# A change to a kernel

A Trainium2 kernel in raw Bass. Each change is traced through the code before it is run; then its result is given, and at the end why.

## The inputs

The reference program's inputs, by name, type and shape:

~~~text
x: float32 [12500, 128]
src: int32 [412500]
dst: int32 [412500]
edge_attr_32: float32 [412500, 32]
edge_weight: float32 [412500]
L0_gnn_w_in: float32 [128, 64]
L0_gnn_b_in: float32 [64]
L0_gnn_w_f1: float32 [32, 64]
L0_gnn_b_f1: float32 [64]
L0_gnn_w_f2: float32 [64, 64]
L0_gnn_b_f2: float32 [64]
L0_gnn_w_o1: float32 [64, 128]
L0_gnn_b_o1: float32 [128]
L0_gnn_w_o2: float32 [128, 128]
L0_gnn_b_o2: float32 [128]
L1_gnn_W: float32 [128, 128]
L1_gnn_b: float32 [128]
L1_gnn_gamma: float32 [128]
L1_gnn_beta: float32 [128]
~~~

## The kernel

This version passes the check below. Parts that the changes do not touch are left out, as marked.

~~~python
from contextlib import ExitStack
import concourse.bass as bass
from concourse import mybir
F32 = mybir.dt.float32
BF16 = mybir.dt.bfloat16
I32 = mybir.dt.int32
U32 = mybir.dt.uint32
F16 = mybir.dt.float16
ALU = mybir.AluOpType
ACT = mybir.ActivationFunctionType
AX = mybir.AxisListType
P = 128
N, E = 12500, 412500
D, F, R = 128, 64, 32
J = 8
GE = J * P
G = -(-E // GE)
# ... lines 18 to 24 left out
NP, NC = 125, 100
# ... lines 26 to 33 left out
HI = -(-(N + 1) // P)
# ... lines 35 to 48 left out
NBK = HI
BT = 36
BROWS = BT * P
FULL = 3840
# ... lines 53 to 60 stand in the diff
HN = 13
HPADS = (HG * HN - G) * GE
# ... lines 63 to 66 left out
def over(eng, n, body):
    with eng.Fori(0, n // 2) as i:
# ... lines 69 to 78 left out
def staged(eng, n, stage):
    def near(g):
        return [(k, k % 2, k // 2) if 0 <= k < n else None for k in (g - 1, g, g + 1)]
    stage(*near(-1))
    stage(*near(0))
    with eng.Fori(0, (n - 3) // 2) as i:
        for g in (1, 2):
            stage(*[(2 * i + k, k % 2, i + k // 2) for k in (g - 1, g, g + 1)])
    for g in (n - 2, n - 1, n):
        stage(*near(g))
def staged_wide(eng, n, stage):
    def near(k):
        return {d: (k + d, (k + d) % 2, (k + d) // 2) if 0 <= k + d < n else None for d in range(-2, 4)}
# ... lines 92 to 103 left out
class Memory:
    def __init__(self, nc, ctx):
        def sb(name, shape, dt=F32):
            return ctx.enter_context(nc.sbuf_tensor(name, shape, dt))
        self.h_tab = nc.dram_tensor("h_tab", [NT, F], F32)
        self.h_parts = nc.dram_tensor("h_parts", [NT, 3 * F], BF16)
        self.y_tab = nc.dram_tensor("y_tab", [NT, D], F32)
        self.y_parts = nc.dram_tensor("y_parts", [NT, 3 * D], BF16)
# ... lines 112 to 117 stand in the diff
        self.dst_hl = nc.dram_tensor("dst_hl", [GC * P, 2, GE], BF16)
        self.deg_tab = nc.dram_tensor("deg_tab", [2, NT], F32)
        self.dinv_tab = nc.dram_tensor("dinv_tab", [N], F32)
# ... lines 121 to 130 left out
        self.big = sb("big", [P, BIG])
# ... lines 132 to 137 stand in the diff
        self.hb16 = self.big[:, 23792:25456].bitcast(BF16)
        self.work = self.big[:, 16128:16128 + WORK]
        at = 16128 + WORK
        def view(parts, width):
            nonlocal at
            at += width
            return self.big[0:parts, at - width:at]
# ... lines 145 to 159 left out
        at = 31232
        self.below = view(P, P)
        self.iota_w = view(P, P)
        self.bo2_s = view(NP, D)
        at = 32256
# ... lines 165 to 167 left out
        self.cnt = [self.big[:, a:a + 3136].bitcast(BF16).rearrange("l (h s) -> l h s", h=HALF) for a in (18816, 21952)]
# ... lines 169 to 176 left out
        self.turn = [self.big[:, 18816 + 2048 * t:20864 + 2048 * t] for t in range(4)]
# ... lines 178 to 184 left out
        self.scattered = [ctx.enter_context(nc.semaphore(f"rows_scattered{s}")) for s in range(2)]
# ... lines 186 to 189 left out
    per = NT * width // P // 3
# ... lines 191 to 202 left out
def setup_stages(nc, m, io):
    ps, work = m.ps, m.work
# ... lines 205 to 224 left out
    hot = m.arena[:, 8192:8192 + (HA + HB) * HG * J // 2].bitcast(BF16)
    hot_a = hot[:, 0:HA * HG * J].rearrange("p (g a j) -> p g a j", a=HA, j=J)
    hot_b = hot[:, HA * HG * J:].rearrange("p (g b j) -> p g b j", b=HB, j=J)
    twins = m.arena[:, 11056:12288].bitcast(BF16)
    fold = work[:, 5632:5632 + HA]
    fold_up = work[:, 5646:5646 + HA]
    own = work[:, 5660:5660 + J]
# ... lines 232 to 246 stand in the diff
    strays = m.spare[:, 8 + GC:8 + GC + 64].rearrange("p (n t k) -> p n t k", n=2, t=TILES)
# ... lines 248 to 260 left out
    with ExitStack() as ctx:
        def sem(name):
            sems.append(nc.alloc_semaphore(name="setup_" + name))
            return sems[-1]
# ... lines 265 to 282 left out
        s_count = sem("buckets_counted")
        s_fold, s_folded, s_broken = sem("fold_made"), sem("counts_folded"), sem("limits_broken")
# ... lines 285 to 310 left out
        def _(act):
# ... lines 312 to 334 left out
            def stage(before, here, after):
# ... lines 336 to 407 left out
        def _(pe):
# ... lines 409 to 458 left out
            def stage(before, here, after):
                if after:
                    turn_x(*after[:2])
                if here:
                    products(*here[:2])
                    if here[1] == 1:
                        count_digits(here[2])
# ... lines 466 to 474 stand in the diff
            nc.vector.memset(m.w1_s[:, :, :], 0.0)
# ... lines 476 to 484 left out
            nc.vector.memset(m.split[0:1, :], float(P)).then_inc(s_const, 1)
# ... lines 486 to 545 left out
            nc.vector.tensor_scalar(m.stat, m.hi16, float(BROWS), None, ALU.mult).then_inc(s_dig, 1)
            dve.wait_ge(s_own, 5)
            nc.vector.tensor_scalar(own, m.iota_w[:, 0:J], pid[:, 1:2], None, ALU.is_equal)
            nc.vector.tensor_scalar(fold_up, m.iota_w[:, 0:HA], pid[:, 2:3], None, ALU.is_equal).then_inc(s_own, 1)
            nc.vector.tensor_scalar(pid[:, 3:4], pid[:, 2:3], 1.0, None, ALU.subtract).then_inc(s_own, 1)
            dve.wait_ge(s_own, 7)
            nc.vector.scalar_tensor_tensor(fold, m.iota_w[:, 0:HA], pid[:, 3:4], fold_up, ALU.is_equal,
                                           ALU.subtract).then_inc(s_fold, 1)
            nc.vector.tensor_scalar(inner, pid[0:HA, 0:1], float(HA - 1), None, ALU.is_lt)
            nc.vector.tensor_scalar(extra, pid[0:HA, 0:1], float(HA - 1), float(HPADS), ALU.is_ge, ALU.mult).then_inc(s_fold, 1)
            dve.wait_ge(s_dig, 6)
            def count_buckets(t):
                nc.vector.tensor_tensor(diag, psB.rearrange("p (b j) -> p b j", b=HB),
                                        own[0:HA * J, :].unsqueeze(1).to_broadcast([HA * J, HB, J]), ALU.mult).then_inc(s_count, 1)
                dve.wait_ge(s_count, 2 * t + 1)
                nc.vector.tensor_reduce(per_b[:, HB * t:HB * t + HB], diag, AX.X, ALU.add).then_inc(s_count, 1)
# ... lines 562 to 571 stand in the diff
                for b in range(HB):
                    last = nc.vector.tensor_scalar(hot_b[:, :, b, :], m.hb16[:, cols].rearrange("p (g j) -> p g j", j=J), float(b), None, ALU.is_equal)
# ... lines 574 to 577 left out
            def mark_twins(n):
                d, part = n % (J - 1) + 1, slice(half * (n // (J - 1)), half * (n // (J - 1)) + half)
                same = twins[:, 0:half * (J - d)].rearrange("p (g j) -> p g j", g=half)
                dve.wait_ge(s_twin, 2 * n)
                nc.vector.tensor_tensor(same, hi_of[:, part, d:J], hi_of[:, part, 0:J - d], ALU.is_equal).then_inc(s_twin, 1)
                dve.wait_ge(s_twin, 2 * n + 1)
                nc.vector.tensor_tensor(rank_of[:, part, d:J], rank_of[:, part, d:J], same, ALU.add).then_inc(s_twin, 1)
# ... lines 585 to 613 left out
            nc.vector.scalar_tensor_tensor(b2_row, b2_mid, m.ident[0:3, 1:2], b2_row, ALU.mult, ALU.add).then_inc(s_b2, 1)
            dve.wait_ge(s_b2, 6)
            for j in range(J):
                nc.vector.scalar_tensor_tensor(m.b2_s[:, F * j:F * j + F], b2_low, m.ident[0:3, 2:3], b2_row,
                                               ALU.mult, ALU.add).then_inc(s_b2, 1)
# ... lines 619 to 621 left out
            nc.vector.tensor_scalar(work[:, 5950:5951], m.trash[:, 0:1], float(TRASH), None, ALU.subtract).then_inc(s_bc, 1)
# ... lines 623 to 626 left out
            nc.vector.tensor_tensor(low, start, lead, ALU.subtract).then_inc(s_bound, 1)
            nc.vector.tensor_tensor(high, psS[0:1, P:P + DENSE].rearrange("o (b g) -> o b g", g=GB), lead,
                                    ALU.subtract).then_inc(s_bound, 1)
            dve.wait_ge(s_bound, 2)
            nc.vector.tensor_scalar(bounds[:, 0:DENSE], bounds[:, 0:DENSE], 0.0, float(NT), ALU.is_lt, ALU.mult).then_inc(s_bound, 1)
            dve.wait_ge(s_bound, 3)
            nc.vector.tensor_reduce(limits[:, 0:1], bounds, AX.X, ALU.max)
# ... lines 634 to 651 stand in the diff
            dve.wait_ge(s_bound, 5)
            dve.wait_ge(s_split, 2 * NB + 2)
            nc.vector.tensor_scalar(m.negwin[:, :], m.base_bc[:, :], work[:, 5950:5951], -1.0, ALU.add, ALU.mult).then_inc(s_bc, 1)
            nc.vector.tensor_reduce(flag_f, limits, AX.X, ALU.max).then_inc(s_fl, 1)
            dve.wait_ge(s_fl, 1)
            nc.vector.tensor_scalar(m.flag_i[:, :], flag_f, float(P), None, ALU.is_lt).then_inc(s_fl, 1)
    return sems
def thirds(eng, body):
    with eng.Fori(0, NBK // 3) as i:
        for t in range(3):
# ... lines 662 to 667 stand in the diff
    nc.all_engine_barrier()
def filter_stages(nc, m, io):
    ps, work = m.ps, m.work
    def slots(at, width, n=2):
        return [work[:, at + width * s:at + width * s + width] for s in range(n)]
    attr = slots(0, J * R)
    weight = slots(512, J)
# ... lines 675 to 684 left out
    row = [v.bitcast(BF16).rearrange("p (j c) -> p j c", j=J) for v in slots(8176, J * MROW // 2)]
    far = work[:, 9728:10240].bitcast(BF16)
    tile_hot = m.spare[:, 0:NBK]
    prod = work[:, 10240:10240 + NBK * J].rearrange("p (h j) -> p h j", j=J)
    digit = work[:, 11024:11024 + NBK * J // 2].bitcast(BF16).rearrange("p (h j) -> p h j", j=J)
    lower = work[:, 11416:11544]
    sidx = [v.bitcast(U32) for v in slots(11544, J)]
# ... lines 692 to 705 stand in the diff
    e_log1p = work[:, 3088:3600]
    e_relu = work[:, 3600:4112]
    e_hid = slots(4112, 512)
    gidx = [v.bitcast(U32) for v in slots(11788, J)]
    grow = slots(5136, J * F)
    one_lo = work[:, 6160:6672].bitcast(BF16)
    one_hi = work[:, 6672:6672 + 396].bitcast(BF16)
    same = [v.bitcast(BF16) for v in slots(7136, J * P // 2)]
# ... lines 714 to 726 left out
    deg_hl = work[0:NHI, 8160:8160 + P]
# ... lines 728 to 733 stand in the diff
    ps_rank = ps[:, 4, 0:NBK]
    ps_attr = ps[:, 5, 0:2 * P]
    ps_dst = ps[:, 6:8, :].rearrange("p a b -> p (a b)")
    ps_bucket = [ps[:, t, 0:3 * F] for t in range(3)]
# ... lines 738 to 742 left out
    with ExitStack() as ctx:
        def sem(name):
            sems.append(nc.alloc_semaphore(name="filter_" + name))
            return sems[-1]
# ... lines 747 to 749 left out
        scattered = m.scattered
        attr_turned, attr_copied, hid_made, ln_made, hid_done = (
            sem("attr_turned"), sem("attr_copied"), sem("hid_made"), sem("ln_made"), sem("hid_done"))
        act_steps, window_turn = sem("act_steps"), sem("window_turn")
# ... lines 754 to 763 left out
        deg_turned, deg_added, gidx_done, pool_turn = (
            sem("deg_turned"), sem("deg_added"), sem("gidx_done"), sem("pool_turn"))
        digits, onehots, deg_counted, deg_stored = (
# ... lines 767 to 772 stand in the diff
        tabs_in, added_up, agg_put = sem("tables_in"), sem("tables_summed"), sem("agg_put")
        block = ctx.enter_context(nc.Block())
        def load_attr(sp, g, s, last):
            at = E - GE if last else g * GE
            sp.dma_start(attr[s], io["edge_attr"][bass.ds(at, GE), :].rearrange("(p j) r -> p (j r)", p=P)).then_inc(edges_in[s], 16)
        def load_weight(sp, g, s, last):
            at = E - GE if last else g * GE
            sp.dma_start(weight[s], io["edge_weight"][bass.ds(at, GE)].rearrange("(p j) -> p j", p=P)).then_inc(window_in[s], 16)
        def sync_windows(sp):
# ... lines 782 to 788 left out
            def turn(k, s):
                before = k - 1
                sp.wait_ge(dst_out, before)
                load_edges(k, s)
                sp.wait_ge(msg_done, before)
                sp.sem_inc(window_turn, 1)
                load_window(before, 1 - s)
            def zero_hole(b):
                sp.dma_start(hole_rows(m, b * BROWS + FULL), hole_zeros(m)).then_inc(holes_put, 16)
# ... lines 798 to 800 left out
            sp.dma_start(degrow.rearrange("o (n c) -> o n c", c=ZERO_COLS),
                         m.zeros[0:1, :].unsqueeze(1).to_broadcast([1, NT // ZERO_COLS, ZERO_COLS])).then_inc(deg_zeroed, 16)
            zero_hole(NBK - 2)
            with sp.Fori(0, NBK // 2 - 1) as i:
# ... lines 805 to 813 stand in the diff
            load_window(G - 2, 1)
# ... lines 815 to 818 left out
            sp.dma_start(m.deg_tab[1, :].rearrange("(h l) -> h l", l=P), m.zeros[0:NHI, 0:P]).then_inc(deg_stored, 16)
# ... lines 820 to 828 stand in the diff
                sp.dma_start(m.agg_sum[bass.ds(b * P, P), :], agg[t]).then_inc(agg_out[t], 16)
            def turn(b, t, i):
                if not isinstance(b, int):
                    sp.wait_ge(bucket_summed, b + 4)
# ... lines 833 to 840 stand in the diff
            for b in range((NBK - 3) // 3 * 3, NBK):
                if b + 3 < NBK:
# ... lines 843 to 848 stand in the diff
            def load_edges(g, s, last=False):
# ... lines 850 to 856 left out
            with sp.Fori(0, (G - 3) // 2) as i:
                for s in range(2):
# ... lines 859 to 862 left out
                    sp.sem_inc(window_turn, 1)
# ... lines 864 to 895 left out
        def pe_windows(pe):
# ... lines 897 to 935 left out
            def degrees(g, s):
                pe.wait_ge(deg_added, free(g))
                pe.matmul(ps_deg, count[s], m.ident[:, :], start=True, stop=True).then_inc(deg_turned, 1)
# ... lines 939 to 945 stand in the diff
                    hidden(after[0])
                if here:
                    prefix(here[0])
                    rows(*here)
                    filters(*here[:2])
                    degrees(*here[:2])
                    totals(here[0])
# ... lines 953 to 956 left out
            pe.sem_inc(deg_turned, 2)
# ... lines 958 to 969 stand in the diff
            def hidden(g, s, turn):
# ... lines 971 to 1011 left out
            def stage(before, here, after):
                if after:
                    hidden(*after)
                if here:
                    degrees(*here)
                    filters(*here[:2])
                if after:
                    spread_src(*after[:2])
                if before:
                    add_rows(*before[:2])
# ... lines 1022 to 1047 left out
        def act_windows(act):
# ... lines 1049 to 1052 left out
            def pick_rows(g, s):
# ... lines 1054 to 1059 left out
                nc.scalar.activation(pick[s], far, ACT.Relu, bias=1.0, scale=-1.0, accum_out=count[s]).then_inc(pick_done, 1)
            def stage(before, here, after):
                if after:
                    g = after[0]
                    act.wait_ge(attr_turned, ready(g, 0))
                    act.wait_ge(hid_made, free(g))
                    nc.scalar.copy(attrT, ps_attr).then_inc(attr_copied, 1)
                if before:
                    g, s, turn = before
                    act.wait_ge(msg_done, ready(g, 1))
                    act.wait_ge(scattered[s], 128 * turn + 16 * PUT)
                    nc.scalar.copy(row[s][:, :, 0:F], msg.rearrange("p (j f) -> p j f", j=J)).then_inc(high_done, 1)
                if after:
                    act_log1p(act, after[0], log1p, relu, 0)
                if before:
                    g, s, _ = before
                    act.wait_ge(rest_done, ready(g, 0))
                    nc.scalar.copy(row[s][:, :, F:2 * F], msg.rearrange("p (j f) -> p j f", j=J)).then_inc(mid_done, 1)
                if after:
# ... lines 1079 to 1089 stand in the diff
            act.sem_inc(sum_copied, 1)
            def stage(before, here, after):
                if after:
                    g = after[0]
                    act.wait_ge(attr_turned, ready(g, 0))
                    act.wait_ge(hid_made, free(g))
                    nc.scalar.copy(e_attrT, e_ps_attr).then_inc(attr_copied, 1)
                if before:
                    g, s, _ = before
                    act.wait_ge(msg_done, ready(g, 1))
                    act.wait_ge(sum_made, free(g))
                    nc.scalar.copy(parts[s][:, 0:J * F], e_msg).then_inc(high_done, 1)
                if after:
                    act_log1p(act, after[0], e_log1p, e_relu, 0)
                if before:
                    g, s, _ = before
                    act.wait_ge(rest_done, ready(g, 0))
                    nc.scalar.copy(parts[s][:, J * F:2 * J * F], e_msg).then_inc(mid_done, 1)
                if after:
                    act_log1p(act, after[0], e_log1p, e_relu, 1)
                if before:
                    g, s, _ = before
                    act.wait_ge(sum_made, ready(g, 2))
                    for k in range(K):
                        act.wait_ge(m.agg_added[k], 32 * g + ZEROED - 32)
                    nc.scalar.copy(summed[s], e_ps_sum).then_inc(sum_copied, 1)
# ... lines 1116 to 1136 left out
        def dve_windows(dve):
# ... lines 1138 to 1156 left out
            def ranks(g, s):
                dve.wait_ge(prefix_made, ready(g, 0))
                nc.vector.tensor_tensor(prod, hot, ps_rank.unsqueeze(2).to_broadcast([P, NBK, J]), ALU.mult).then_inc(rank_mul, 1)
                dve.wait_ge(rank_mul, ready(g, 0))
                nc.vector.tensor_reduce(rank[s], prod.rearrange("p h j -> p j h"), AX.X, ALU.add).then_inc(rank_done, 1)
            def rest(g, s):
                dve.wait_ge(high_done, ready(g, 0))
                nc.vector.tensor_tensor(msg.rearrange("p (j f) -> p j f", j=J), msg.rearrange("p (j f) -> p j f", j=J),
                                        row[s][:, :, 0:F], ALU.subtract).then_inc(rest_done, 1)
            def low(g, s):
# ... lines 1167 to 1169 left out
                nc.vector.tensor_tensor(row[s][:, :, 2 * F:3 * F], msg.rearrange("p (j f) -> p j f", j=J), row[s][:, :, F:2 * F],
                                        ALU.subtract).then_inc(low_done, 1)
# ... lines 1172 to 1174 left out
            def degrees(g):
                base = dve.value_load(m.base_i[0:1, bass.ds(g, 1)], min_val=0, max_val=N)
                dve.wait_ge(deg_turned, ready(g, 2))
# ... lines 1178 to 1188 stand in the diff
                if here:
                    ranks(*here[:2])
                if before:
                    low(*before[:2])
# ... lines 1193 to 1212 stand in the diff
            dve.wait_ge(srcT_done, 1)
            dve.sem_inc(same_done, 1)
            def hots(g, s):
# ... lines 1216 to 1262 left out
            def stage(before, here, after):
                if before:
                    message(*before)
                if here:
                    matches(*here, range(0, J // 2))
                if before:
                    rest(*before[:2])
                if here:
                    matches(*here, range(J // 2, J))
                if before:
                    low(*before[:2])
                    places(*before[:2])
                if after:
                    indices(*after[:2])
                    dve_hidden(dve, after[0], e_hid[after[1]], e_relu, e_log1p)
                    hots(*after[:2])
# ... lines 1279 to 1294 left out
        def pool_windows(pool):
# ... lines 1296 to 1298 left out
            def scatter(g, s, turn):
                pool.wait_ge(idx_done, ready(g, 0))
                pool.wait_ge(low_done, ready(g, 1))
                pool.sem_inc(pool_turn, 1)
                for j in range(J):
                    nc.gpsimd.indirect_dma_start(
                        out=m.msg_tab[:, :], out_offset=bass.IndirectOffsetOnAxis(ap=sidx[s][:, j:j + 1], axis=0),
                        in_=row[s][:, j, :], in_offset=None).then_inc(scattered[s], 16)
# ... lines 1307 to 1309 left out
            pool.wait_ge(holes_put, 16 * (NBK - 1))
            with pool.Fori(EARLY * HG // 2, G // 2) as i:
# ... lines 1312 to 1314 left out
            def fold(b, t, i):
                pool.wait_ge(sums_out, b + 4)
                pool.sem_inc(pool_turn, 1)
# ... lines 1318 to 1323 stand in the diff
            thirds(pool, fold)
        def pool_general(pool):
            for k in range(K):
                zero_table(pool, m.agg_tab[k], F, m.zeros, m.agg_added[k])
            def gather(g, s, turn):
                pool.wait_ge(gidx_done, ready(g, 0))
                if not isinstance(g, int):
                    pool.wait_ge(msg_done, g)
                pool.sem_inc(pool_turn, 1)
# ... lines 1333 to 1379 left out
        self.steps, self.waited, self.rooted, self.normed = sem("ln_steps"), sem("ln_waited"), sem("ln_rooted"), sem("ln_normed")
# ... lines 1381 to 1418 left out
def node_update(nc, m, io):
    ps, work = m.ps, m.work
# ... lines 1421 to 1435 left out
    with ExitStack() as ctx:
        def sem(name):
            return ctx.enter_context(nc.semaphore(name))
# ... lines 1439 to 1453 left out
        def _(sp):
# ... lines 1455 to 1471 left out
            def stage(at):
                if at[3] and not (isinstance(at[3][0], int) and at[3][0] < 2):
                    g, s, _ = at[3]
                    sp.wait_ge(agg_turned, free(g))
                    load(g, s)
                if at[-2]:
                    store_parts(*at[-2][:2])
                if at[-1]:
                    store_x(*at[-1][:2])
# ... lines 1481 to 1487 left out
        def _(pool):
# ... lines 1489 to 1504 left out
            def stage(at):
                if at[1]:
                    add_bias(at[1][0])
                if at[-2]:
                    split_y(*at[-2][:2])
            staged_wide(pool, NB, stage)
        @block.tensor
        def _(pe):
# ... lines 1513 to 1554 left out
            def stage(at):
                if at[1]:
                    turn_agg(*at[1])
                if at[-2]:
                    turn_y(*at[-2][:2])
                if at[-1]:
                    turn_x(*at[-1][:2])
                if at[0]:
                    output(*at[0][:2])
                if at[1]:
                    hidden(at[1][0])
                if at[-1]:
                    times_w(at[-1][0])
            staged_wide(pe, NB, stage)
        @block.scalar
        def _(act):
# ... lines 1571 to 1619 left out
            def stage(at):
                if at[1]:
                    copy_agg(at[1][0])
                if at[-2]:
                    mid_part(*at[-2][:2])
                if at[-1]:
                    copy_x(at[-1][0])
                if at[1]:
                    abs_relu(at[1][0])
                if at[0]:
                    norm_root(nc, act, norm, *at[0][:2])
                if at[-1]:
                    scale_y(*at[-1])
                if at[1]:
                    exp_ln(at[1][0])
                if at[-1]:
                    high_part(*at[-1])
# ... lines 1637 to 1640 left out
        def _(dve):
# ... lines 1642 to 1652 left out
            def stage(at):
# ... lines 1654 to 1678 left out
def graph_layer(nc, m, io):
    ps, work = m.ps, m.work
    def slots(at, width):
        return [work[:, at + width * s:at + width * s + width] for s in range(2)]
# ... lines 1683 to 1685 left out
    same = slots(2048, J * P)
# ... lines 1687 to 1702 left out
    with ExitStack() as ctx:
        def sem(name):
            return ctx.enter_context(nc.semaphore(name))
# ... lines 1706 to 1708 left out
        win_made, win_added, pool_turn = sem("window_made"), sem("window_added"), sem("y_pool_turn")
# ... lines 1710 to 1765 left out
        def dense_products(pe):
# ... lines 1767 to 1778 left out
            def count(k, i):
# ... lines 1780 to 1850 left out
        def dense_hots(dve):
# ... lines 1852 to 1873 left out
            def hots(k, b, h, i):
# ... lines 1875 to 2131 left out
def norm_and_store(nc, m, io):
    ps, work = m.ps, m.work
# ... lines 2134 to 2143 left out
    with ExitStack() as ctx:
        def sem(name):
            return ctx.enter_context(nc.semaphore(name))
# ... lines 2147 to 2151 left out
        waited = sem("ln2_waited")
# ... lines 2153 to 2185 left out
        def _(act):
# ... lines 2187 to 2194 left out
            def stage(before, here, after):
                if after:
                    q, s, _ = after
                    act.wait_ge(turned_back, free(q))
                    nc.scalar.activation(turned[s].rearrange("f (t p) -> f t p", t=B), rows[:, bass.ds(q * B, B), :],
                                         ACT.Relu, bias=shift, scale=scale).then_inc(relu_done, 1)
                if before:
                    q, s, turn = before
                    act.wait_ge(stored[s], 16 * turn + 16)
                    norm_rows_on_act(nc, act, m, norm, q, s, xn[s])
                if here:
                    norm_root(nc, act, norm, *here[:2])
            staged(act, NB, stage)
        @block.vector
        def _(dve):
# ... lines 2210 to 2245 left out
            def stage(before, here, after):
                if before:
                    norm_shift(nc, dve, norm, *before[:2])
                if here:
                    residual(*here)
# ... lines 2251 to 2259 left out
def kernel(**inputs):
# ... lines 2261 to 2264 left out
    arrays, io = {}, {}
    for name, given in INPUTS.items():
        a = np.ascontiguousarray(inputs[given])
        arrays[f"in_{name}"] = a
        io[name] = nc.dram_tensor(f"in_{name}", a.shape, mybir.dt.from_np(a.dtype), kind="ExternalInput").ap()
    io["out"] = nc.dram_tensor("out", (N, D), F32, kind="ExternalOutput").ap()
# ... lines 2271 to 2273 left out
~~~

## The check

Each version is built for the chip and then run in the instruction-level simulator with its race detector on. The run must end, and the outputs must be finite and agree with the reference within bounds. A version can fail by a data race, a semaphore race, a deadlock, NaN or inf, wrong values, a read of memory that it has not written, or a refusal by the build. The simulator fills memory that was never written with NaN and refuses most reads of bytes that still belong to an earlier tile.

## Change 1, to the kernel above

~~~diff
--- before.py
+++ after.py
@@ -53,8 +53,14 @@
 HOLE = BROWS - FULL
 LAST = FULL // HOLE + 1
 PUT = (4 + LAST) // 2
-EARLY = 6
+EARLY, LATER = 6, 9
+SEG = (13, 8)
+SEG_AT = (0, 13 * P)
+REST_AT = sum(SEG) * P
+REST = BT - sum(SEG)
+SEG_FROM = (201, 299)
 WIDE = 112
+X_USED = 5858
 MROW = 3 * F + 2
 HA, HB = 13, 8
 HG = 32
@@ -112,6 +118,7 @@
         self.x1_tab = nc.dram_tensor("x1_tab", [N, D], F32)
         self.agg_tab = [nc.dram_tensor(f"agg_tab{k}", [NT, F], F32) for k in range(K)]
         self.agg_sum = nc.dram_tensor("agg_sum", [NT, F], F32)
+        self.agg_parts = nc.dram_tensor("agg_parts", [NBK * P, 2 * F], F32)
         self.msg_tab = nc.dram_tensor("msg_tab", [NBK * BROWS, MROW], BF16)
         self.out_tab = [nc.dram_tensor(f"out_tab{k}", [NT, D], F32) for k in range(K)]
         self.src_hl = nc.dram_tensor("src_hl", [GC * P, 2, GE], BF16)
@@ -132,6 +139,7 @@
         self.ps = ctx.enter_context(nc.psum_tensor("ps", [P, 8, 512], F32))
         self.xs_flat = self.big[0:NP, 0:NC * D]
         self.xs = self.xs_flat.rearrange("p (c d) -> p c d", c=NC)
+        self.xs_wide = self.big[:, 0:X_USED]
         self.srcT = self.big[:, 12800:16128]
         self.stat = self.big[:, 12800:16128]
         self.hi16 = self.big[:, 22128:23792].bitcast(BF16)
@@ -232,15 +240,15 @@
     pid = work[:, 5668:5672]
     pid_i = work[:, 5672:5676].bitcast(I32)
     diag = work[0:HA * J, 5676:5676 + HB * J].rearrange("p (b j) -> p b j", b=HB)
-    per_b = work[0:HA * J, 5776:5776 + 2 * HB]
-    cnt = work[0:HA, 5740:5740 + 2 * HB]
-    broken = work[0:HA, 5800:5800 + 3 * HB]
+    per_b = work[0:HA * J, 5776:5776 + 3 * HB]
+    cnt = work[0:HA, 5740:5740 + 3 * HB]
+    broken = work[0:HA, 5800:5800 + 5 * HB]
     worst = work[0:HA, 5772:5773]
     one13 = work[0:HA, 5773:5774]
     inner = work[0:HA, 5774:5775]
     extra = work[0:HA, 5775:5776]
     psB = ps[0:HA * J, 4, 0:HB * J]
-    psN = ps[0:HA, 5, 0:2 * HB]
+    psN = ps[0:HA, 5, 0:3 * HB]
     psV = ps[0:1, 5, 64:65]
     lim = m.spare[:, 0:2 * GC]
     spans = m.spare[:, 8:8 + GC + 64]
@@ -466,9 +474,9 @@
             staged(pe, NB, stage)
             count_digits(HN - 1)
             pe.wait_ge(s_fold, 2)
-            pe.wait_ge(s_count, 4)
+            pe.wait_ge(s_count, 6)
             pe.matmul(psN, fold[0:HA * J, :], per_b, start=True, stop=True).then_inc(s_folded, 1)
-            pe.wait_ge(s_broken, 7)
+            pe.wait_ge(s_broken, 9)
             pe.matmul(psV, worst, one13, start=True, stop=True).then_inc(s_folded, 1)
         @block.vector
         def _(dve):
@@ -562,10 +570,10 @@
             def digit_hots(k):
                 if k:
                     dve.wait_ge(s_hist, k)
-                if k == EARLY:
+                if k in (EARLY, LATER):
                     dve.wait_ge(s_own, 7)
-                    count_buckets(0)
-                    dve.wait_ge(s_count, 2)
+                    count_buckets(0 if k == EARLY else 1)
+                    dve.wait_ge(s_count, 2 if k == EARLY else 4)
                 cols = slice(k * HG * J, (k + 1) * HG * J)
                 for a in range(HA):
                     nc.vector.tensor_scalar(hot_a[:, :, a, :], m.hi16[:, cols].rearrange("p (g j) -> p g j", j=J), float(HB * a), None, ALU.is_ge)
@@ -634,18 +642,20 @@
             nc.vector.tensor_reduce(limits[:, 1:2], psS[0:1, 0:P], AX.X, ALU.max).then_inc(s_bound, 1)
             dve.wait_ge(s_bound, 4)
             dve.wait_ge(s_hist, HN)
-            count_buckets(1)
+            count_buckets(2)
             dve.wait_ge(s_folded, 1)
             nc.vector.tensor_scalar(cnt, psN, -1.0, None, ALU.mult).then_inc(s_broken, 1)
             dve.wait_ge(s_broken, 1)
-            nc.vector.tensor_tensor(cnt[:, HB + 1:HB + 2], cnt[:, HB + 1:HB + 2], extra, ALU.subtract).then_inc(s_broken, 1)
+            nc.vector.tensor_tensor(cnt[:, 2 * HB + 1:2 * HB + 2], cnt[:, 2 * HB + 1:2 * HB + 2], extra, ALU.subtract).then_inc(s_broken, 1)
             dve.wait_ge(s_broken, 2)
-            nc.vector.tensor_scalar(broken[:, 0:HB], cnt[:, HB:2 * HB], float(BROWS), None, ALU.is_gt).then_inc(s_broken, 1)
-            nc.vector.tensor_scalar(broken[:, HB:2 * HB], cnt[:, HB:2 * HB], float(FULL), None, ALU.is_lt).then_inc(s_broken, 1)
-            nc.vector.tensor_scalar(broken[:, 2 * HB:3 * HB], cnt[:, 0:HB], float(FULL), None, ALU.is_gt).then_inc(s_broken, 1)
-            dve.wait_ge(s_broken, 5)
-            nc.vector.tensor_scalar(broken[:, HB + 1:2 * HB], broken[:, HB + 1:2 * HB], inner, None, ALU.mult).then_inc(s_broken, 1)
-            dve.wait_ge(s_broken, 6)
+            early, later, final = (cnt[:, HB * t:HB * t + HB] for t in range(3))
+            for t, (count, limit, op) in enumerate(((final, BROWS, ALU.is_gt), (early, FULL, ALU.is_gt), (final, FULL, ALU.is_lt),
+                                                    (early, SEG_AT[1], ALU.is_lt), (later, REST_AT, ALU.is_lt))):
+                nc.vector.tensor_scalar(broken[:, HB * t:HB * t + HB], count, float(limit), None, op).then_inc(s_broken, 1)
+            dve.wait_ge(s_broken, 7)
+            short = broken[:, 2 * HB:5 * HB].rearrange("p (t b) -> p t b", b=HB)[:, :, 1:HB]
+            nc.vector.tensor_scalar(short, short, inner, None, ALU.mult).then_inc(s_broken, 1)
+            dve.wait_ge(s_broken, 8)
             nc.vector.tensor_reduce(worst, broken, AX.X, ALU.max).then_inc(s_broken, 1)
             dve.wait_ge(s_folded, 2)
             nc.vector.tensor_scalar(limits[:, 2:3], psV, float(NT), None, ALU.mult).then_inc(s_bound, 1)
@@ -662,6 +672,38 @@
             body(3 * i + t, t, i)
     for b in range(NBK - NBK % 3, NBK):
         body(b, b % 3, b // 3)
+def bucket_rows(b):
+    return BT if isinstance(b, int) and b == NBK - 1 else REST
+def slot_of(part, here):
+    return (here[1] - SEG_FROM[part[0]]) % 2
+def staged_parts(eng, n, stage):
+    def near(g):
+        return [(k, k % 2, k // 2) if 0 <= k < n else None for k in (g - 1, g, g + 1)]
+    def part(g):
+        for phase, at in enumerate(SEG_FROM):
+            if at <= g <= at + NBK - 1:
+                return phase, g - at
+        return None
+    def loop(a, z):
+        with eng.Fori(0, (z - a) // 2) as i:
+            for c in (a, a + 1):
+                at = part(a)
+                stage(*[(2 * i + k, k % 2, i + k // 2) for k in (c - 1, c, c + 1)],
+                      (at[0], 2 * i + c - SEG_FROM[at[0]]) if at else None)
+    def alone(g):
+        stage(*near(g), part(g))
+    alone(-1)
+    alone(0)
+    loop(1, SEG_FROM[0])
+    alone(SEG_FROM[0])
+    loop(SEG_FROM[0] + 1, SEG_FROM[0] + NBK - 1)
+    alone(SEG_FROM[0] + NBK - 1)
+    alone(SEG_FROM[1])
+    loop(SEG_FROM[1] + 1, SEG_FROM[1] + NBK - 1)
+    alone(SEG_FROM[1] + NBK - 1)
+    loop(SEG_FROM[1] + NBK, n - 2)
+    for g in (n - 2, n - 1, n):
+        alone(g)
 def filter_layer(nc, m, io):
     sems = filter_stages(nc, m, io)
     nc.clear_and_free_semaphores(sems)
@@ -692,14 +734,23 @@
     rank = slots(11560, J)
     count = slots(11576, 1)
     degrow = m.arena[0:1, :]
+    seg = [m.xs_wide[:, SEG[0] * MROW // 2 * t:SEG[0] * MROW // 2 * (t + 1)].bitcast(BF16).rearrange("p (r c) -> p r c", c=MROW)
+           for t in range(2)]
+    seg_hot = m.xs_wide[:, 2522:2522 + P * SEG[0] // 2].bitcast(BF16)
+    seg_low = m.xs_wide[:, 3354:3362].bitcast(BF16)
+    seg_small = m.xs_wide[:, 3362:3362 + F]
+    seg_agg = [m.xs_wide[:, 3426 + F * t:3426 + F * t + F] for t in range(2)]
+    node_early = m.xs_wide[:, 3554:3554 + P * BT // 2].bitcast(BF16).rearrange("p (n r) -> p n r", r=BT)
     bucket = [m.arena[:, BT * MROW // 2 * t:BT * MROW // 2 * (t + 1)].bitcast(BF16).rearrange("p (r c) -> p r c", c=MROW)
               for t in range(3)]
-    node_hot = [v.bitcast(BF16).rearrange("p (n r) -> p n r", r=BT) for v in slots(0, P * BT // 2, 3)]
+    node_hot = [v.bitcast(BF16) for v in slots(0, P * BT // 2, 3)]
     node_of = work[:, 6912:9216].bitcast(BF16).rearrange("p (n r) -> p n r", r=BT)
     low_bits = [v.bitcast(BF16) for v in slots(9216, BT // 2, 3)]
     sums = slots(9280, 3 * F, 3)
     small = slots(9856, F, 3)
     agg = slots(10048, F, 3)
+    before_rest = slots(10240, 2 * F, 3)
+    first_parts = slots(10624, F, 3)
     e_attr, e_weight = attr, weight
     e_srow = [v[0:2, :].bitcast(BF16) for v in slots(544, GE // 2)]
     e_attrT = work[:, 2832:3088]
@@ -728,6 +779,7 @@
     tabs = work[0:NP, 0:K * B * F].rearrange("p (k n) -> p k n", k=K)
     half_sum = [work[0:NP, 1024 + 256 * t:1280 + 256 * t] for t in range(3)]
     ps_deg = ps[0:1, 0, 0:P]
+    ps_seg = ps[:, 0, P:P + 3 * F]
     ps_hid = ps[:, 1, :]
     ps_filt = ps[:, 2, :]
     ps_row = ps[:, 3, :]
@@ -767,6 +819,12 @@
             sem("dst_digits"), sem("onehots_done"), sem("deg_counted"), sem("deg_stored"))
         deg_final, tables_put, srcT_done = sem("deg_final"), sem("tables_put"), sem("srcT_done")
         bucket_in = [sem(f"bucket_loaded{t}") for t in range(3)]
+        parts_in, parts_out = [sem(f"parts_loaded{t}") for t in range(3)], [sem("parts_stored0"), sem("parts_stored1")]
+        seg_in = [sem("segment_loaded0"), sem("segment_loaded1")]
+        seg_seen = sem("segment_seen")
+        seg_lows, seg_hots, seg_summed, seg_halves, seg_folded = (
+            sem("segment_lows"), sem("segment_hots"), sem("segment_summed"), sem("segment_halves"), sem("segment_folded"))
+        x_back, parts_added = sem("x_loaded_again"), sem("parts_added")
         agg_out = [sem(f"agg_stored{t}") for t in range(3)]
         low_put, nodes_hot, bucket_summed, sums_out, halves, agg_done = (
             sem("low_bits"), sem("node_hots"), sem("bucket_summed"), sem("sums_copied"), sem("agg_halves"), sem("agg_done"))
@@ -805,9 +863,50 @@
                 for s in range(2):
                     turn(2 * i + s + 2, s)
                     zero_hole(2 * i + s)
-            with sp.Fori(NBK // 2 - 1, (G - 3) // 2) as i:
+            def load_seg(phase, k, s):
+                q = (NBK - 1) * phase + k
+                if phase == 1 and isinstance(k, int) and k == 0:
+                    sp.wait_ge(seg_summed, NBK)
+                if not isinstance(k, int) or k >= 2:
+                    sp.wait_ge(seg_summed, q)
+                sp.sem_inc(window_turn, 1)
+                n = SEG[phase]
+                sp.dma_start(seg[s].rearrange("p r c -> p (r c)")[:, 0:n * MROW],
+                             m.msg_tab[bass.ds(k * BROWS + SEG_AT[phase], n * P), :].rearrange("(p r) c -> p (r c)", p=P)
+                             ).then_inc(seg_in[s], 16)
+            def store_seg(phase, k, s):
+                sp.wait_ge(seg_folded, (NBK - 1) * phase + k + 2)
+                sp.sem_inc(window_turn, 1)
+                sp.dma_start(m.agg_parts[bass.ds(k * P, P), F * phase:F * phase + F], seg_agg[s]).then_inc(parts_out[s], 16)
+            def turn_alone(k):
+                turn(k, k % 2)
+                for phase, at in enumerate(SEG_FROM):
+                    if 0 <= k - 4 - at < NBK - 1:
+                        store_seg(phase, k - 4 - at, (k - at) % 2)
+                for phase, at in enumerate(SEG_FROM):
+                    if k == at + 1 and phase == 0:
+                        for s in range(2):
+                            sp.wait_ge(scattered[s], 64 * EARLY * HG + 16 * PUT)
+                    if k == at + 1 and phase == 1:
+                        for s in range(2):
+                            sp.wait_ge(scattered[s], 64 * LATER * HG + 16 * PUT)
+                    if 0 <= k - 1 - at < NBK - 1:
+                        load_seg(phase, k - 1 - at, (k - 1 - at) % 2)
+            with sp.Fori(NBK // 2 - 1, SEG_FROM[0] // 2) as i:
                 for s in range(2):
                     turn(2 * i + s + 2, s)
+            done = 2 * (SEG_FROM[0] // 2) + 2
+            for phase, at in enumerate(SEG_FROM):
+                for k in range(done, at + 4):
+                    turn_alone(k)
+                with sp.Fori(0, (NBK - 4) // 2) as i:
+                    for c in (4, 5):
+                        turn(2 * i + at + c, (at + c) % 2)
+                        store_seg(phase, 2 * i + c - 4, c % 2)
+                        load_seg(phase, 2 * i + c - 1, (c - 1) % 2)
+                done = at + NBK
+            for k in range(done, G - 1):
+                turn_alone(k)
             sp.wait_ge(dst_out, G - 2)
             load_edges(G - 1, 0, last=True)
             sp.wait_ge(msg_done, G - 2)
@@ -820,9 +919,17 @@
             sp.wait_ge(deg_stored, 32)
             sp.wait_ge(scattered[0], 128 * (G // 2 + 1) + 16 * PUT)
             sp.wait_ge(scattered[1], 128 * (G // 2) + 16 * PUT)
+            for s in range(2):
+                sp.wait_ge(parts_out[s], 16 * (NBK - s))
             def load_bucket(b, t):
-                sp.dma_start(bucket[t].rearrange("p r c -> p (r c)"),
-                             m.msg_tab[bass.ds(b * BROWS, BROWS), :].rearrange("(p r) c -> p (r c)", p=P)).then_inc(bucket_in[t], 16)
+                if isinstance(b, int) and b == NBK - 1:
+                    sp.dma_start(bucket[t].rearrange("p r c -> p (r c)"),
+                                 m.msg_tab[b * BROWS:(b + 1) * BROWS, :].rearrange("(p r) c -> p (r c)", p=P)).then_inc(bucket_in[t], 16)
+                    return
+                sp.dma_start(bucket[t].rearrange("p r c -> p (r c)")[:, 0:REST * MROW],
+                             m.msg_tab[bass.ds(b * BROWS + REST_AT, REST * P), :].rearrange("(p r) c -> p (r c)", p=P)).then_inc(bucket_in[t], 16)
+            def load_parts(b, t):
+                sp.dma_start(before_rest[t], m.agg_parts[bass.ds(b * P, P), :]).then_inc(parts_in[t], 16)
             def store_agg(b, t):
                 sp.wait_ge(agg_done, b + 4)
                 sp.sem_inc(window_turn, 1)
@@ -833,8 +940,11 @@
                     sp.sem_inc(window_turn, 1)
                     load_bucket(b + 3, t)
                 store_agg(b, t)
+                if not isinstance(b, int):
+                    load_parts(b + 3, t)
             for t in range(3):
                 load_bucket(t, t)
+                load_parts(t, t)
             with sp.Fori(0, (NBK - 3) // 3) as i:
                 for t in range(3):
                     turn(3 * i + t, t, i)
@@ -843,6 +953,8 @@
                     sp.wait_ge(bucket_summed, b + 4)
                     load_bucket(b + 3, b % 3)
                 store_agg(b, b % 3)
+                if b + 3 < NBK - 1:
+                    load_parts(b + 3, b % 3)
             for t in range(3):
                 sp.wait_ge(agg_out[t], 16 * ((NBK + 2 - t) // 3) + 16)
         def sync_general(sp):
@@ -939,7 +1051,18 @@
             def totals(g):
                 pe.wait_ge(rank_mul, ready(g, 0))
                 pe.matmul(ps_rank, m.below[:, :], tile_hot, start=False, stop=False, skip_group_check=True).then_inc(total_made, 1)
-            def stage(before, here, after):
+            def sum_seg(phase, k, s):
+                q = (NBK - 1) * phase + k
+                n = SEG[phase]
+                pe.wait_ge(seg_hots, q + 2)
+                pe.wait_ge(seg_folded, q + 1)
+                hots = seg_hot[:, 0:P * n].rearrange("p (n r) -> p n r", r=n)
+                for r in range(n):
+                    mm = pe.matmul(ps_seg, hots[:, :, r], seg[s][:, r, 0:3 * F], start=(r == 0), stop=(r == n - 1))
+                mm.then_inc(seg_summed, 1)
+            def stage(before, here, after, part):
+                if part and not (isinstance(part[1], int) and part[1] == 0):
+                    sum_seg(part[0], part[1] - 1, slot_of(part, here) ^ 1)
                 if after:
                     turn_attr(*after)
                     spread_dst(*after[:2])
@@ -958,12 +1081,15 @@
             pe.sem_inc(bucket_summed, 3)
             pe.matmul(ps_rank, m.zeros[0:1, 0:P], m.zeros[0:1, 0:NBK], start=True, stop=False, skip_group_check=True)
             pe.wait_ge(tables_put, 4)
-            staged(pe, G, stage)
+            pe.sem_inc(seg_summed, 1)
+            staged_parts(pe, G, stage)
             def add_bucket(b, t, i):
                 pe.wait_ge(nodes_hot, b + 4)
                 pe.wait_ge(sums_out, b + 1)
-                for r in range(BT):
-                    mm = pe.matmul(ps_bucket[t], node_hot[t][:, :, r], bucket[t][:, r, 0:3 * F], start=(r == 0), stop=(r == BT - 1))
+                n = bucket_rows(b)
+                hots = node_hot[t][:, 0:P * n].rearrange("p (n r) -> p n r", r=n)
+                for r in range(n):
+                    mm = pe.matmul(ps_bucket[t], hots[:, :, r], bucket[t][:, r, 0:3 * F], start=(r == 0), stop=(r == n - 1))
                 mm.then_inc(bucket_summed, 1)
             thirds(pe, add_bucket)
         def pe_general(pe):
@@ -1079,11 +1205,16 @@
                     act_log1p(act, after[0], log1p, relu, 1)
                     pick_rows(*after[:2])
             staged(act, G, stage)
+            act.wait_ge(seg_folded, 2 * (NBK - 1) + 1)
+            act.wait_ge(tables_put, 6)
+            for a, z in ((0, WIDE), (WIDE, NP)):
+                act.dma_start(m.xs_flat[a:z, 0:X_USED], io["x"].rearrange("(p c) d -> p (c d)", p=NP)[a:z, 0:X_USED]).then_inc(x_back, 16)
             def copy_sums(b, t, i):
                 act.wait_ge(bucket_summed, b + 4)
                 act.wait_ge(agg_done, b + 1)
                 nc.scalar.copy(sums[t], ps_bucket[t]).then_inc(sums_out, 1)
             thirds(act, copy_sums)
+            act.wait_ge(x_back, 32)
         def act_general(act):
             act.sem_inc(attr_copied, 1)
             act.sem_inc(ln_made, 1)
@@ -1178,11 +1309,37 @@
                 here = degrow[:, bass.ds(base, P)]
                 nc.vector.tensor_tensor(here, here, ps_deg, ALU.add).then_inc(deg_added, 1)
                 dve.wait_ge(deg_added, ready(g, 1))
-            def stage(before, here, after):
+            def fold_seg(phase, k, s):
+                q = (NBK - 1) * phase + k
+                dve.wait_ge(seg_summed, q + 2)
+                dve.sem_inc(seg_seen, 1)
+                nc.vector.tensor_copy(seg_small, ps_seg[:, 2 * F:3 * F]).then_inc(seg_halves, 1)
+                dve.wait_ge(seg_halves, 2 * q + 1)
+                nc.vector.tensor_tensor(seg_small, seg_small, ps_seg[:, F:2 * F], ALU.add).then_inc(seg_halves, 1)
+                dve.wait_ge(seg_halves, 2 * q + 2)
+                dve.wait_ge(parts_out[s], part_stores(phase, s, k))
+                nc.vector.tensor_tensor(seg_agg[s], seg_small, ps_seg[:, 0:F], ALU.add).then_inc(seg_folded, 1)
+            def hot_seg(phase, k, s):
+                q = (NBK - 1) * phase + k
+                n = SEG[phase]
+                dve.wait_ge(seg_in[s], seg_loads(phase, s, k))
+                dve.wait_ge(seg_hots, q + 1)
+                nc.vector.tensor_copy(seg_low[:, 0:n], seg[s][:, 0:n, 3 * F]).then_inc(seg_lows, 1)
+                dve.wait_ge(seg_lows, q + 1)
+                dve.wait_ge(seg_summed, q + 1)
+                nc.vector.tensor_tensor(seg_hot[:, 0:P * n].rearrange("p (n r) -> p n r", r=n), node_early[:, :, 0:n],
+                                        seg_low[:, 0:n].unsqueeze(1).to_broadcast([P, P, n]), ALU.is_equal).then_inc(seg_hots, 1)
+            def seg_loads(phase, s, k):
+                return 16 * (((NBK - s) // 2) * phase + 1) + 8 * (k - s)
+            def part_stores(phase, s, k):
+                return 16 * (((NBK - s) // 2) * phase + 1) + 8 * (k - s)
+            def stage(before, here, after, part):
                 if before:
                     message(*before[:2])
                 if here:
                     rank_hots(here[0])
+                if part and not (isinstance(part[1], int) and part[1] == 0):
+                    fold_seg(part[0], part[1] - 1, slot_of(part, here) ^ 1)
                 if before:
                     degrees(before[0])
                     rest(*before[:2])
@@ -1193,20 +1350,29 @@
                     places(*before[:2])
                 if after:
                     dve_hidden(dve, after[0], hid[after[1]], relu, log1p)
-            staged(dve, G, stage)
+                if part and not (isinstance(part[1], int) and part[1] == NBK - 1):
+                    hot_seg(part[0], part[1], slot_of(part, here))
+            for t in range(2):
+                dve.sem_inc(parts_out[t], 16)
+            dve.sem_inc(seg_folded, 1)
+            dve.sem_inc(seg_hots, 1)
+            nc.vector.tensor_copy(node_early, m.iota_w[:, :].unsqueeze(2).to_broadcast([P, P, BT])).then_inc(tables_put, 1)
+            dve.wait_ge(tables_put, 5)
+            staged_parts(dve, G, stage)
             dve.sem_inc(deg_final, 1)
             dve.wait_ge(total_made, free(G))
             dve.wait_ge(bucket_in[0], 16)
-            nc.vector.tensor_copy(node_of, m.iota_w[:, :].unsqueeze(2).to_broadcast([P, P, BT])).then_inc(tables_put, 1)
-            dve.wait_ge(tables_put, 5)
+            nc.vector.tensor_copy(node_of, node_early).then_inc(tables_put, 1)
+            dve.wait_ge(tables_put, 6)
             def hot_nodes(b, t, i):
                 dve.wait_ge(bucket_in[t], 16 * i + 16)
                 dve.wait_ge(nodes_hot, b + 1)
-                nc.vector.tensor_copy(low_bits[t], bucket[t][:, :, 3 * F]).then_inc(low_put, 1)
+                n = bucket_rows(b)
+                nc.vector.tensor_copy(low_bits[t][:, 0:n], bucket[t][:, 0:n, 3 * F]).then_inc(low_put, 1)
                 dve.wait_ge(low_put, b + 1)
                 dve.wait_ge(bucket_summed, b + 1)
-                nc.vector.tensor_tensor(node_hot[t], node_of, low_bits[t].unsqueeze(1).to_broadcast([P, P, BT]),
-                                        ALU.is_equal).then_inc(nodes_hot, 1)
+                nc.vector.tensor_tensor(node_hot[t][:, 0:P * n].rearrange("p (n r) -> p n r", r=n), node_of[:, :, 0:n],
+                                        low_bits[t][:, 0:n].unsqueeze(1).to_broadcast([P, P, n]), ALU.is_equal).then_inc(nodes_hot, 1)
             thirds(dve, hot_nodes)
         def dve_general(dve):
             nc.vector.tensor_scalar(m.srcT[:, :], m.srcF[:, :], m.trash[:, 0:1], None, ALU.subtract).then_inc(srcT_done, 1)
@@ -1318,6 +1484,17 @@
                 pool.wait_ge(agg_out[t], 16 * i + 16)
                 pool.sem_inc(pool_turn, 1)
                 nc.gpsimd.tensor_tensor(small[t], sums[t][:, F:2 * F], sums[t][:, 2 * F:3 * F], ALU.add).then_inc(halves, 1)
+                if bucket_rows(b) < BT:
+                    pool.wait_ge(parts_in[t], 16 * i + 16)
+                    pool.sem_inc(pool_turn, 1)
+                    nc.gpsimd.tensor_tensor(first_parts[t], before_rest[t][:, 0:F], before_rest[t][:, F:2 * F], ALU.add).then_inc(parts_added, 1)
+                    pool.wait_ge(parts_added, 2 * b + 1)
+                    pool.sem_inc(pool_turn, 1)
+                    pool.wait_ge(halves, b + 1)
+                    pool.sem_inc(pool_turn, 1)
+                    nc.gpsimd.tensor_tensor(small[t], small[t], first_parts[t], ALU.add).then_inc(parts_added, 1)
+                    pool.wait_ge(parts_added, 2 * b + 2)
+                    pool.sem_inc(pool_turn, 1)
                 pool.wait_ge(halves, b + 1)
                 pool.sem_inc(pool_turn, 1)
                 nc.gpsimd.tensor_tensor(agg[t], sums[t][:, 0:F], small[t], ALU.add).then_inc(agg_done, 1)
~~~

### Trace

1. The diff, hunk by hunk.
 - Constants: LATER=9, SEG=(13,8), REST_AT=2688, REST=15, SEG_FROM=(201,299), X_USED=5858.
 - New DRAM `agg_parts`, and the view `xs_wide` over the columns of x.
 - Setup: `per_b`, `cnt`, `broken` and `psN` grow; `s_count` goes to 6 and `s_broken` to 9.
 - New `staged_parts`, `slot_of` and `bucket_rows`.
 - Filter views: `seg*` and `node_early` in x, `before_rest` and `first_parts` in work, `ps_seg` in bank 0; new semaphores.
 - SP: segment loads and stores in `turn_alone` and a loop, then the final waits and `load_parts`.
 - PE: `sum_seg`, and shorter buckets. ACT: reload of x.
 - DVE: `fold_seg`, `hot_seg`, an earlier `node_early`. Pool: adds the parts.

2. Sizes. HI = ceil(12501/128) = 98, so NBK=98; G=403, BROWS=4608, FULL=3840. The segments take rows 0..1663 and 1664..2687, and the rest takes 15*128=1920 rows, ending at 4608. In x, the two `seg` slots end at 1261 and 2522, `seg_hot` at 3354, `seg_low` at 3362, `seg_small` at 3426, `seg_agg` at 3490 and 3554, and `node_early` at 3554+2304=5858. Nothing overlaps.

3. Do the setup counts still match? `count_buckets` runs for t=0,1,2, two increments each, so `s_count` reaches 6. `s_broken` runs 1, 2, then five give 7, the `inner` product 8, the reduce 9; the waits are 1, 2, 7, 8 and PE's 9. `per_b` is 5776..5799, `broken` 5800..5839, `cnt` 5740..5763, clear of `worst` at 5772. `psN` uses columns 0..23, `psV` column 64. These agree.

4. Stage order. `staged_parts` runs 1..200, 201 alone (part (0,0)), 202..297 (k=1..96), 298 alone (k=97), 299 alone (part (1,0)), 300..395, 396 alone, 397..400, then 401, 402, 403. Each phase handles segments 0..96. `slot_of` takes the parity of g minus an odd start, which is the parity of k, and the `^ 1` uses pick segment k-1's slot. This closes.

5. SP order. The first loop ends at turn 201; alone turns are 202..204, the loop 205..298, alone 299..302, the loop 303..396, alone 397..401. Loads: turns 202, 203, 204 load 0, 1, 2, and the loop loads 3..96. Stores: the loop stores 0..93, and 299..301 store 94..96. Phase 1 repeats this, its last stores at turns 397, 398 and 399. Slot reuse at the start of phase 1, by loads 0 and 1, is covered by `sp.wait_ge(seg_summed, NBK)`: initial 1 plus 97 sums.

6. Does a scatter still in flight touch a loaded segment? Turn 202 waits `64 * EARLY * HG + 16 * PUT` on both semaphores, which is 96 groups of 128 per slot; setup checks the early counts against 1664. Turn 300 waits for 288 groups and setup checks 2688. Later scatters land above. ACT's `scattered[s]` wait before rewriting `row[s]` keeps those counts from being filled by a later group.

7. Do `ps_seg` and `ps_deg` collide in bank 0? The Trainium skill's PSUM page makes any two engines on one bank and quadrant at once an error. PE's `sum_seg` in stage g waits `seg_hots` for the hot made at the end of DVE stage g-1, after that stage's read of `ps_deg`. DVE folds in stage g before its `degrees(g-1)`; PE's `degrees(g)` waits `deg_added`, incremented only after that. Its `start=True` clears bits, not data, and no segment sum is open then. Bank 0 is ordered.

8. `seg_hots` and `seg_folded` start at 1 by DVE `sem_inc`, `seg_summed` by PE. For q=0: the hot waits `seg_summed>=1`, the sum waits hots 2 and folded 1, the fold waits summed 2. For q=193, the last: 194, 195 and 194, 195. Every wait has its producer in an earlier stage or higher up in the same one, so no cycle shows.

9. Store counts: is `parts_out` covered by its waits? DVE gives each 16 first: `dve.sem_inc(parts_out[t], 16)`. Slot 0 stores k=0,2,..,96 in each phase, 49 each, 98 altogether. Its final value is 16*(1+98)=1584. Slot 1 stores 48+48, ending at 16*97=1552. SP's last wait is `sp.wait_ge(parts_out[s], 16 * (NBK - s))`: 1552 for slot 1, exact, but 1568 for slot 0, one store short.

10. Does the fold reach further? For phase 1, s=0, k=96, `part_stores` gives 16*50+8*96=1568, the value just before the last store. That fold precedes the last store, so the store issued at turn 399 from `seg_agg[0]` into rows 96*128.. of `agg_parts` has no printed wait on its completion. The DMA page says DMAs on one issuing queue are not ordered in completion; only the full semaphore count shows it. SP's later waits on `scattered`, `deg_stored` and `agg_out` concern other transfers.

11. Who then touches those bytes? ACT waits `seg_folded` 195 and `tables_put` 6, then writes `m.xs_flat[a:z, 0:X_USED]`, which includes columns 3426..3489, `seg_agg[0]`. `tables_put` 6 follows `bucket_in[0]`, whose load follows SP's 1568 wait; the chain covers all but the last store. The ACT write of x therefore has nothing to order it after that store's read. `load_parts(96, 0)` reads `agg_parts` rows the same store writes, again with no completion wait between; its `agg_done` wait concerns bucket 93.

12. Remaining places. `load_parts` covers 0..96: the loop 3..95, the tail 96; Pool waits 16*i+16, 33 loads for b=96. `before_rest[t]` is reloaded after `agg_done` b+4, after Pool's reads. `parts_added` 2b+1 and 2b+2 match. The work range 10240..10815 lies over `prod`, whose last reader precedes the awaited final scatter. Writers of the first four `tables_put` increments are left out, so PE's wait for 4 cannot be checked beyond that.

13. Weighing. Stage counts, bank 0 and segment reuse hold together. The missing completion is independent of the schedule: slot 0 makes 98 stores above an initial 16, and the wait asks for only 97 of them. The forecast is an unordered pair of DMA accesses, the last store of `seg_agg[0]` against the reload of x, with the read of `agg_parts` for bucket 96 behind it. Doubt remains only if the detector counts transfers of one queue as ordered, which the Trainium skill does not support.

Verdict before the run: it fails with a data race (chance of passing: 24 in 100).

### Result

The version passed the check. It also gave the right result on a Trainium2 chip.

## Why change 1 passed

A near version failed with a data race:

~~~text
RaceCondition: Single-core race (core 0)
WRITE(big) without proper synchronization with prior op WRITE(big) that updates filter_parts_loaded0 to 16, but this WRITE only waited on filter_parts_loaded0 >= 0. Both are SDMA packets (numbered per (queue, engine) ring, over the whole run, in the order their producers registered them): prior is packets on HWDGE queue of SP (qSPDynamicHW) engines 0,1,2,3,4,5,6,7,8,9,10,11,12,13,14,15 (#2117 on engine 0); current is packets on HWDGE queue of SP (qSPDynamicHW) engines 0,1,2,3,4,5,6,7,8,9,10,11,12,13,14,15 (#2123 on engine 0): same ring (engine 0), but no packet from #2117 up to (not including) [cut]
[cut]
~~~

From that version to this one:

~~~diff
--- before.py
+++ after.py
@@ -929,4 +929,5 @@
                 sp.dma_start(bucket[t].rearrange("p r c -> p (r c)")[:, 0:REST * MROW],
                              m.msg_tab[bass.ds(b * BROWS + REST_AT, REST * P), :].rearrange("(p r) c -> p (r c)", p=P)).then_inc(bucket_in[t], 16)
+            def load_parts(b, t):
                 sp.dma_start(before_rest[t], m.agg_parts[bass.ds(b * P, P), :]).then_inc(parts_in[t], 16)
             def store_agg(b, t):
@@ -940,6 +941,9 @@
                     load_bucket(b + 3, t)
                 store_agg(b, t)
+                if not isinstance(b, int):
+                    load_parts(b + 3, t)
             for t in range(3):
                 load_bucket(t, t)
+                load_parts(t, t)
             with sp.Fori(0, (NBK - 3) // 3) as i:
                 for t in range(3):
@@ -950,4 +954,6 @@
                     load_bucket(b + 3, b % 3)
                 store_agg(b, b % 3)
+                if b + 3 < NBK - 1:
+                    load_parts(b + 3, b % 3)
             for t in range(3):
                 sp.wait_ge(agg_out[t], 16 * ((NBK + 2 - t) // 3) + 16)
~~~

The weakest place is the reuse of `before_rest[t]`, which Pool reads late in `fold`. `load_parts(b + 3, t)` follows `store_agg(b, t)`, whose `sp.wait_ge(agg_done, b + 4)` can pass only after Pool has waited on `parts_in[t]` and finished bucket b.

In the near version the parts load sat inside `load_bucket`, so it followed only `sp.wait_ge(bucket_summed, b + 4)`. PE's sums never read `before_rest`. The message shows a later SP load reaching `big` with `filter_parts_loaded0` waited only `>= 0`. The numbers fit the near order: if #2117 is the parts load of bucket 0, then #2123 is that of bucket 3. At that point only bucket 0's own load, issued before #2117, is known to have landed.

The last segment store is ordered too, although `parts_out[0]` is awaited one store short. Bucket 0's load follows it on SP's queue, and both span 128 partitions, so 16 engines. The DMA page says a semaphore increment lands only after every earlier write from that engine. DVE waits `bucket_in[0]`, then increments `tables_put` to 6, which ACT awaits before reloading x. SP's `load_parts(96, 0)` comes far later, behind `agg_done`. The message's ring wording fits this rule.

The trace in hindsight. Step 11 went wrong: "the chain covers all but the last store". The arithmetic of step 9 is right (1584 against a wait of 1568), but the steps after it took `parts_out` as the only evidence of completion.

Step 10 read the DMA page too broadly. That page denies FIFO completion because a later transfer on few engines says nothing about the others. A later transfer from the same queue on all 16, with its full count awaited, does cover earlier writes from those engines.

Step 11 itself named `bucket_in[0]` and `tables_put` 6, the very link that orders the store before ACT's reload. It also set aside `agg_done` because it "concerns bucket 93", though that wait sits behind many completed bucket loads. Step 13 is wrong, for the same reason, that doubt remains only if all transfers of one queue count as ordered: the awaited full count of bucket 0's load is enough.

Step 12 did close the `before_rest[t]` risk correctly, in one line.

To carry over. When an added DMA's own semaphore is awaited one transfer short, check whether a later awaited DMA from the same queue covers all its engines before calling a race. For a reloaded slot, check that the wait before the reload includes that slot's last reader, not the reader of a neighbouring buffer.
